# A change to a kernel

A Trainium2 kernel in raw Bass. Each change is traced through the code before it is run; then its result is given, and at the end why.

## The inputs

The reference program's inputs, by name, type and shape:

~~~text
x: float32 [32, 64, 128]
ctx_1024: float32 [32, 64, 128]
mask_Bx1x1xS2_bk0: bool [32, 1, 1, 64]
L0_xattn_Wq: float32 [128, 128]
L0_xattn_Wk: float32 [128, 128]
L0_xattn_Wv: float32 [128, 128]
L0_xattn_Wo: float32 [128, 128]
L0_ffn_router_w: float32 [16, 128]
L0_ffn_router_bias: float32 [16]
L0_ffn_up_proj: float32 [16, 128, 64]
L0_ffn_gate_proj: float32 [16, 128, 64]
L0_ffn_down_proj: float32 [16, 64, 128]
L0_ffn_sh_gate: float32 [128, 128]
L0_ffn_sh_up: float32 [128, 128]
L0_ffn_sh_down: float32 [128, 128]
~~~

## The kernel

This version passes the check below. Parts that the changes do not touch are left out, as marked.

~~~python
from contextlib import ExitStack
import numpy as np
import concourse.bass as bass
from concourse import mybir
F32 = mybir.dt.float32
F32R = mybir.dt.float32r
U8 = mybir.dt.uint8
U32 = mybir.dt.uint32
ALU = mybir.AluOpType
ACT = mybir.ActivationFunctionType
AX_X = mybir.AxisListType.X
P = 128
BATCHES, S, D = 32, 64, 128
HEADS, DK = 16, 8
TOKENS = BATCHES * S
TILES = TOKENS // P
BPT = P // S
HG = HEADS // 2
HQ = HG // 2
QROWS = HQ * DK
ROWS = BPT * QROWS
PAIRS = HEADS // 2
DV = DK + 1
PW = 32
EXPERTS, E_DIM = 16, 64
EPAIRS = EXPERTS // 2
UNITS = EPAIRS + 1
GT = 4
GROUPS = TILES // GT
GN = GT * P
SPREADS = 4
LN_EPS = 1e-5
W_MOE = 3 * UNITS * P
W_UNIT = 3 * P
W_STEP = W_MOE // TILES
SCORE_SCALE = float(DK) ** 0.5
def build_program(nc, x, ctx_nat, ctx_t, mask_row, mask_col, w_att, router_bias, w_moe, consts, out):
    stack = ExitStack()
    with stack:
        def sb(name, shape, dt=F32):
            return stack.enter_context(nc.sbuf_tensor(name, shape, dt))
        def sem(name):
            return stack.enter_context(nc.semaphore(name))
# ... lines 44 to 46 left out
        half_mask_sb = consts_sb[:, P + HQ:P + HQ + BPT]
        batch_mask_sb = consts_sb[:, P + HQ + BPT:P + HQ + 2 * BPT]
        iota_sb = consts_sb[:, P + HQ + 2 * BPT:]
        bias_sb = sb("bias_sb", [P, EXPERTS])
        w_att_sb = sb("w_att_sb", [P, 4 * D + EXPERTS])
        wq_sb, wk_sb, wv_sb, wo_sb = (w_att_sb[:, i * D:(i + 1) * D] for i in range(4))
        wr_sb = w_att_sb[:, 4 * D:]
        w_moe_sb = sb("w_moe_sb", [P, W_MOE])
        w_hi = sb("w_hi", [P, W_MOE], F32R)
        w_lo = sb("w_lo", [P, W_MOE], F32R)
# ... lines 57 to 66 left out
        valid_col = sb("valid_col", [P, TILES])
        share_key = sb("share_key", [P, BATCHES])
        valid_key = sb("valid_key", [P, BATCHES])
        half_sb = sb("half_sb", [P, P])
        n_valid = sb("n_valid", [P, BATCHES])
        inv_valid = sb("inv_valid", [P, BATCHES])
        inv_half = sb("inv_half", [P, BATCHES])
# ... lines 74 to 86 left out
        pause = sb("pause", [P, 8])
# ... lines 88 to 96 left out
        stats2 = [sb(f"stats2_{p}", [P, 6]) for p in range(2)]
        mv2 = [sb(f"mv2_{p}", [P, 2]) for p in range(2)]
        veps2 = [sb(f"veps2_{p}", [P, 1]) for p in range(2)]
        neg_mean2 = [sb(f"neg_mean2_{p}", [P, 1]) for p in range(2)]
        bias2 = [sb(f"bias2_{p}", [P, 1]) for p in range(2)]
        rstd2 = [sb(f"rstd2_{p}", [P, 1]) for p in range(2)]
        xn2 = [sb(f"xn2_{p}", [P, D]) for p in range(2)]
        xt2 = [sb(f"xt2_{p}", [P, P]) for p in range(2)]
        logit = [sb(f"logit{p}", [P, EXPERTS]) for p in range(2)]
        top_v = [sb(f"top_v{p}", [P, 8]) for p in range(2)]
        top_i = [sb(f"top_i{p}", [P, 8], U32) for p in range(2)]
        top_f = sb("top_f", [P, TILES, 2])
        gap = sb("gap", [P, TILES])
        half_tanh = sb("half_tanh", [P, TILES])
# ... lines 111 to 120 left out
        w_rows = nc.dram_tensor("w_rows", [2, EXPERTS, TILES // 2, P], F32).ap()
        banks = [stack.enter_context(nc.psum_tensor(f"bank{i}", [P, GN], F32)) for i in range(8)]
# ... lines 123 to 126 left out
        s_wproj = sem("s_wproj")
# ... lines 128 to 132 left out
        s_cnt = sem("s_cnt")
# ... lines 134 to 140 left out
        s_half = sem("s_half")
# ... lines 142 to 175 left out
        s_mv2 = sem("s_mv2")
        s_veps2 = sem("s_veps2")
        s_rstd2 = sem("s_rstd2")
        s_nmean2 = sem("s_nmean2")
        s_bias2 = sem("s_bias2")
        s_xn2 = sem("s_xn2")
        s_xt2 = sem("s_xt2")
        s_xt2_hi = sem("s_xt2_hi")
        s_xt2_lo = sem("s_xt2_lo")
        s_w_hi = sem("s_w_hi")
        s_w_lo = sem("s_w_lo")
        s_logit = sem("s_logit")
        s_logit_sb = sem("s_logit_sb")
        s_top_v = sem("s_top_v")
        s_top_i = sem("s_top_i")
        s_top_f = sem("s_top_f")
# ... lines 192 to 215 left out
        count_ps = banks[7]
        score_ps = banks[5:7]
# ... lines 218 to 220 left out
        at_ps, wo_ps, tail_ps = (bank[:, 0:P] for bank in banks[2:5])
        gate_ps = [banks[5], banks[7]]
        up_ps = [banks[6], banks[0]]
        ct_ps = [banks[2][:, (2 + h) * P:(3 + h) * P] for h in range(2)]
        moe_ps = banks[3]
        yt_ps = banks[4]
        yt_half = [banks[4], banks[1]]
        LEAD, TRAIL = -1, 3
        STEPS = 4
        def peel(step, t):
            step(t, t % 2, lambda lag: 0 <= t - lag < TILES)
        def pipeline(eng, step):
            for t in range(LEAD + 1, TILES):
                step(t, t % 2, lambda lag: 0 <= t - lag < TILES)
        def expert_slots(eng, slot, first):
            for m in range(first, UNITS):
                slot(0, m)
            with eng.Fori(0, GROUPS - 1) as i:
                for m in range(UNITS):
                    slot(i + 1, m)
            for m in range(2):
                slot(GROUPS, m)
        def exists(g, m, back=0):
            n = g * UNITS + m - back if isinstance(g, int) else 0
            return 0 <= n < GROUPS * UNITS
        def back_to_buffer(m):
            return {0: 1, 1: 3}.get(m, 2)
        def last_half(h):
            first = (GROUPS - 1) * GT + h * GT // 2
            return slice(first, first + GT // 2)
        def hid_pieces(g, m):
            last_unit = isinstance(g, int) and (g, m) == (GROUPS, 0)
            return [slice(h * GN // 2, (h + 1) * GN // 2) for h in range(2)] if last_unit else [slice(0, GN)]
        def wait_hid(eng, g, m):
            if m == 0:
                eng.wait_ge(s_hid_u, g * UNITS + 1)
            elif m > 0:
                eng.wait_ge(s_hid, g * EPAIRS + m)
            else:
                eng.wait_ge(s_hid, g * EPAIRS + (m + 1))
        def half_tiles(half):
            return slice(half * TILES // 2, (half + 1) * TILES // 2)
        def weigh_experts(ops, half):
            tiles = half_tiles(half)
            for k, dst in ((0, comb), (1, comb_b)):
                last = ops.tensor_tensor(dst[:, tiles, :], dst[:, tiles, :],
                                         w_top[:, tiles, k:k + 1].broadcast_to([P, TILES // 2, EXPERTS]), ALU.mult)
            last.then_inc(s_route[half], 1)
        def join_experts(eng, ops, half):
            tiles = half_tiles(half)
            eng.wait_ge(s_route[half], 1)
            ops.tensor_tensor(comb[:, tiles, :], comb[:, tiles, :], comb_b[:, tiles, :], ALU.add).then_inc(s_comb[half], 1)
        def w_slice(w, u, kind):
            c = (3 * u + kind) * P
            return w[:, c:c + P]
        block = stack.enter_context(nc.Block())
        @block.sync
        def _(sp):
            sp.dma_start(x_sb[:, 0:GT, :], x_view[:, 0:GT, :]).then_inc(s_x[0], 16)
            sp.dma_start(consts_sb[:, :], consts).then_inc(s_const, 16)
            for p in range(2):
                sp.dma_start(ctxt_sb[p][:, :], ctx_t[:, p * GN:(p + 1) * GN]).then_inc(s_ctxt[p], 16)
                sp.dma_start(ctx_sb[p][:, :, :], ctx_view[:, p * GT:(p + 1) * GT, :]).then_inc(s_ctx[p], 16)
                sp.dma_start(x_sb[:, (p + 1) * GT:(p + 2) * GT, :], x_view[:, (p + 1) * GT:(p + 2) * GT, :]).then_inc(s_x[p + 1], 16)
            sp.dma_start(x_sb[:, 3 * GT:, :], x_view[:, 3 * GT:, :]).then_inc(s_x[3], 16)
            for p in range(2):
                g = p + 2
                sp.wait_ge(s_ctxv, g - 1)
                sp.dma_start(ctx_sb[p][:, :, :], ctx_view[:, g * GT:(g + 1) * GT, :]).then_inc(s_ctx[p], 16)
                sp.wait_ge(s_v, g - 1)
                sp.dma_start(ctxt_sb[p][:, :], ctx_t[:, g * GN:(g + 1) * GN]).then_inc(s_ctxt[p], 16)
            sp.dma_start(w_moe_sb[:, :], w_moe).then_inc(s_wmoe, 16)
            def store_rows(half):
                sp.wait_ge(s_ct_sb, half + 1)
                sp.dma_start(w_rows[half].rearrange("e t k -> t e k"), comb_t[half][:, :]).then_inc(s_w_rows, 16)
            def spread_weights(n):
                g, pair = divmod(n, EPAIRS)
                if n >= SPREADS:
                    sp.wait_ge(s_hid, n - SPREADS + 1)
                for e in range(2):
                    rows = w_rows[g // 2, 2 * pair + e, (g % 2) * GT:(g % 2 + 1) * GT, :]
                    sp.dma_start(spread[n % SPREADS][e * E_DIM:(e + 1) * E_DIM, :],
                                 rows.rearrange("(o t) k -> o (t k)", o=1).broadcast_to([E_DIM, GN]))\
                        .then_inc(s_spread[n % SPREADS], 16)
            def store_result(n):
                sp.wait_ge(s_y, n + 1)
                tiles = slice(n * GT, (n + 1) * GT) if n < GROUPS - 1 else last_half(n - (GROUPS - 1))
                sp.dma_start(out_view[:, tiles, :], x_sb[:, tiles, :]).then_inc(s_out, 16)
            store_rows(0)
            sp.wait_ge(s_w_rows, 16)
            for n in range(GROUPS * EPAIRS):
                if n == EPAIRS + SPREADS:
                    store_rows(1)
                    sp.wait_ge(s_w_rows, 32)
                spread_weights(n)
                if n >= EPAIRS and n % EPAIRS == SPREADS + 1:
                    store_result(n // EPAIRS - 1)
            for n in range(GROUPS - 1, GROUPS + 1):
                store_result(n)
            sp.wait_ge(s_out, 16 * (GROUPS + 1))
        @block.gpsimd
        def _(pool):
            nc.gpsimd.memset(half_sb[:, :], 0.5).then_inc(s_half, 1)
            nc.gpsimd.memset(neg_half[:, :], -0.5).then_inc(s_half, 1)
            nc.gpsimd.memset(eps_sb[:, :], LN_EPS).then_inc(s_half, 1)
            nc.gpsimd.memset(v_all[:, TILES // 2:, :, :, :, :].rearrange("p t b j e d -> p (t b j e d)"), 0.0)\
                .then_inc(s_zero[1], 1)
            pool.wait_ge(s_half, 3)
            def rstd1_of(g):
                p = g % 2
                pool.wait_ge(s_mv1, g + 1)
                nc.gpsimd.tensor_tensor(veps1[p][:, :], mv1[p][:, :, 1], eps_sb[:, :], ALU.add).then_inc(s_veps1, 1)
                pool.wait_ge(s_veps1, g + 1)
                nc.gpsimd.tensor_tensor(rstd1[p][:, :], veps1[p][:, :], neg_half[:, :], ALU.pow).then_inc(s_rstd1, 1)
            def mix_of(g):
                mix = mix_all[:, g * GT:(g + 1) * GT, :]
                blk = mix.rearrange("p t (b s) -> p (t b) s", b=BPT)
                pool.wait_ge(s_mrow, g + 1)
                nc.gpsimd.tensor_tensor(
                    blk, blk,
                    inv_half[:, g * GT * BPT:(g + 1) * GT * BPT].rearrange("p (b o) -> p b o", o=1)
                    .broadcast_to([P, GT * BPT, S]), ALU.mult).then_inc(s_mean, 1)
                pool.wait_ge(s_mean, g + 1)
                nc.gpsimd.tensor_tensor(mix, mix, ident_sb.rearrange("p (o s) -> p o s", o=1).broadcast_to([P, GT, P]),
                                        ALU.add).then_inc(s_mix, 1)
            def q_block(t, p, first):
                if not first:
                    pool.wait_ge(s_score[1], t - 1)
                nc.gpsimd.tensor_tensor(
                    q_blk[p][:, :, :, :],
                    q_all[:, bass.ds(t, 1), :, :].rearrange("p o g (c s) -> p (o g) c s", c=1).broadcast_to([P, 2, BPT, S]),
                    batch_mask_sb.rearrange("p (o b e) -> p o b e", o=1, e=1).broadcast_to([P, 2, BPT, S]), ALU.mult)
            def k_blocks(t, p):
                nc.gpsimd.tensor_tensor(
                    k_blk[p][:, :, :, :],
                    k_all[:, bass.ds(t, 1), :, :].rearrange("p o j (h s) -> p (o j) h s", h=1).broadcast_to([P, 2, HQ, S]),
                    hmask_sb.rearrange("p (o h e) -> p o h e", o=1, e=1).broadcast_to([P, 2, HQ, S]),
                    ALU.mult).then_inc(s_blk, 1)
# ... lines 359 to 371 left out
            k_blocks(1, 1)
            pool.wait_ge(s_q_sb, GROUPS)
            pool.wait_ge(s_k_sb, GROUPS)
            LOW_WEIGHTS = ((0, 1, 2), (3, 4), (5, 6), (7, 8))
            def low_weights(u):
                cols = slice(u * W_UNIT, (u + 1) * W_UNIT)
                pool.wait_ge(s_w_hi, min(TILES, -(-(u + 1) * W_UNIT // W_STEP)))
                nc.gpsimd.tensor_tensor(w_lo[:, cols], w_moe_sb[:, cols], w_hi[:, cols].bitcast(F32),
                                        ALU.subtract).then_inc(s_w_lo, 1)
            def step(t, p, on):
                if on(-2):
                    q_block(t + 2, p, first=False)
                if on(2):
                    pool.wait_ge(s_mv2, t - 1)
                    nc.gpsimd.tensor_tensor(veps2[p][:, :], mv2[p][:, 1:2], eps_sb[:, 0:1], ALU.add).then_inc(s_veps2, 1)
                    pool.wait_ge(s_veps2, t - 1)
                    nc.gpsimd.tensor_tensor(rstd2[p][:, :], veps2[p][:, :], neg_half[:, 0:1],
                                            ALU.pow).then_inc(s_rstd2, 1)
                    pool.wait_ge(s_rstd2, t - 1)
                    pool.wait_ge(s_nmean2, t - 1)
                    nc.gpsimd.tensor_tensor(bias2[p][:, :], neg_mean2[p][:, :], rstd2[p][:, :], ALU.mult).then_inc(s_bias2, 1)
                if on(-2):
                    k_blocks(t + 2, p)
                elif t - (TILES - 2) < len(LOW_WEIGHTS):
                    for u in LOW_WEIGHTS[t - (TILES - 2)]:
                        low_weights(u)
                if on(2):
                    cols = bass.ds((t - 2) * P, P)
                    pool.wait_ge(s_xt2_hi, t - 1)
                    nc.gpsimd.tensor_tensor(xt2_lo[:, cols], xt2[p][:, :], xt2_hi[:, cols].bitcast(F32),
                                            ALU.subtract).then_inc(s_xt2_lo, 1)
            pipeline(pool, step)
            for t in range(TILES, TILES + TRAIL):
                peel(step, t)
            pool.wait_ge(s_w_top, 2)
            weigh_experts(nc.gpsimd, 1)
            join_experts(pool, nc.gpsimd, 1)
        @block.scalar
        def _(act):
            act.dma_start(mcol8[:, :], mask_col).then_inc(s_mask_col, 16)
            act.dma_start(mrow8[:, :], mask_row.broadcast_to([P, TOKENS])).then_inc(s_mask_row, 16)
            act.dma_start(w_att_sb[:, :], w_att).then_inc(s_wproj, 16)
            act.dma_start(bias_sb[:, :], router_bias.broadcast_to([P, EXPERTS])).then_inc(s_wproj, 16)
            def mask_row_of(g):
                nc.scalar.copy(mix_all[:, g * GT:(g + 1) * GT, :].rearrange("p t k -> p (t k)"),
                               mrow8[:, g * GN:(g + 1) * GN]).then_inc(s_mrow, 1)
            act.wait_ge(s_mask_row, 16)
            mask_row_of(0)
            act.wait_ge(s_vcol, 1)
            def mask_ctx(g):
                act.wait_ge(s_ctx[g % 2], 16 * (g // 2 + 1))
                if g >= 2:
                    act.wait_ge(s_cmix, g - 1)
                for i in range(GT):
                    last = nc.scalar.mul(ctxv_sb[g % 2][:, i, :], ctx_sb[g % 2][:, i, :],
                                         valid_col[:, g * GT + i:g * GT + i + 1])
                last.then_inc(s_ctxv, 1)
            def project(g, p):
                act.wait_ge(s_xt, g + 1)
                nc.scalar.copy(xt_sb[p][:, :], xt_ps[:, :]).then_inc(s_xt_sb, 1)
                if g + 1 < GROUPS:
                    mask_row_of(g + 1)
                act.wait_ge(s_cmix, g + 1)
                nc.scalar.copy(cmix_sb[p][:, :], cmix_ps[:, :]).then_inc(s_cmix_sb, 1)
                if g + 1 < GROUPS:
                    mask_ctx(g + 1)
                else:
                    peel(step, LEAD)
                act.wait_ge(s_q, g + 1)
                nc.scalar.copy(q_all[:, g * GT:(g + 1) * GT, :, :].rearrange("p t g s -> p g t s"),
                               q_ps[:, :].rearrange("p (g t s) -> p g t s", g=2, t=GT)).then_inc(s_q_sb, 1)
                act.wait_ge(s_k, g + 1)
                nc.scalar.copy(k_all[:, g * GT:(g + 1) * GT, :, :].rearrange("p t g s -> p g t s"),
                               k_ps[:, :].rearrange("p (g t s) -> p g t s", g=2, t=GT)).then_inc(s_k_sb, 1)
            mask_ctx(0)
            def step(t, p, on):
                q = 1 - p
                if isinstance(t, int) and t == TILES - 4:
                    tanh_of(0)
                if on(0):
                    cols = bass.ds(t * W_STEP, W_STEP)
                    nc.scalar.copy(w_hi[:, cols], w_moe_sb[:, cols]).then_inc(s_w_hi, 1)
                def transposed(h):
                    act.wait_ge(s_pt[h], t + 1)
                    nc.scalar.copy(prob_t[p][:, h * GT:(h + 1) * GT, :],
                                   pt_ps[h][:, :].rearrange("p (j q) -> p j q", q=P)).then_inc(s_pt_sb[h], 1)
                def exponentials(g):
                    act.wait_ge(s_sub[g], t + 2)
                    nc.scalar.activation(prob[q][:, g * GN:(g + 1) * GN], prob[q][:, g * GN:(g + 1) * GN], ACT.Exp,
                                         scale=SCORE_SCALE).then_inc(s_exp[g], 1)
                if on(0):
                    transposed(0)
                if on(2):
                    act.wait_ge(s_bias2, t - 1)
                    nc.scalar.activation(xn2[p][:, :], x_sb[:, bass.ds(t - 2, 1), :].rearrange("p o d -> p (o d)"),
                                         ACT.Identity, scale=rstd2[p][:, :], bias=bias2[p][:, :]).then_inc(s_xn2, 1)
                if on(1):
                    act.wait_ge(s_at, t)
                    nc.scalar.copy(att_t[q][:, :], at_ps[:, 0:P]).then_inc(s_at_sb, 1)
                if on(0):
                    transposed(1)
                if on(2):
                    act.wait_ge(s_xt2, t - 1)
                    cols = bass.ds((t - 2) * P, P)
                    nc.scalar.copy(xt2[p][:, :], tail_ps[:, 0:P])
                    nc.scalar.copy(xt2_hi[:, cols], tail_ps[:, 0:P]).then_inc(s_xt2_hi, 1)
                if on(-1):
                    exponentials(0)
                if on(0):
                    act.wait_ge(s_pvt, t + 1)
                    nc.scalar.copy(pvt_sb[:, :], pvt_ps).then_inc(s_pvt_sb, 1)
                if on(-1):
                    exponentials(1)
                if isinstance(t, int) and t == TILES - 1:
                    weights_to_sbuf(0)
            def tanh_of(half):
                tiles = slice(half * TILES // 2, (half + 1) * TILES // 2)
                act.wait_ge(s_top_f, (half + 1) * TILES // 2)
                nc.scalar.activation(half_tanh[:, tiles], gap[:, tiles], ACT.Tanh, scale=0.5).then_inc(s_tanh, 1)
            for g in range(GROUPS):
                project(g, g % 2)
            def silu(g, m):
                n, r = g * UNITS + m, m % 2
                act.wait_ge(s_gate, n + 1)
                if exists(g, m, back=2):
                    act.wait_ge(s_hid_u, n - back_to_buffer(m) + 1)
                nc.scalar.activation(sig[r][:, :], gate_ps[r][:, :], ACT.Silu).then_inc(s_sig, 1)
            def high_part(g, m):
                n, k = g * UNITS + m, (m - 1) % 3
                wait_hid(act, g, m - 1)
                if exists(g, m, back=4):
                    act.wait_ge(s_down, n - 3)
                for cols in hid_pieces(g, m):
                    nc.scalar.copy(hid_hi[k][:, cols], hid[k][:, cols]).then_inc(s_hid_hi, 1)
            def weights_to_sbuf(half):
                act.wait_ge(s_ct, half + 1)
                nc.scalar.copy(comb_t[half][:, :], ct_ps[half]).then_inc(s_ct_sb, 1)
            def slot(g, m):
                if m == 2 and exists(g, m, back=UNITS):
                    act.wait_ge(s_down, g * UNITS)
                    nc.scalar.copy(moe_t[:, :], moe_ps[:, :]).then_inc(s_moe_sb, 1)
                if exists(g, m):
                    silu(g, m)
                if exists(g, m, back=1):
                    high_part(g, m)
                if isinstance(g, int) and (g, m) == (0, UNITS - 1):
                    weights_to_sbuf(1)
# ... lines 519 to 535 left out
        def _(dve):
            def norm1(g, p):
                dve.wait_ge(s_x[g], 16)
                for i in range(GT):
                    nc.vector.bn_stats(stats1[p][:, i, :], x_sb[:, g * GT + i, :]).then_inc(s_stat1, 1)
                dve.wait_ge(s_stat1, (g + 1) * GT)
                for i in range(GT):
                    last = nc.vector.bn_aggr(mv1[p][:, i, :], stats1[p][:, i, :])
                last.then_inc(s_mv1, 1)
            def scale1(g, p):
                dve.wait_ge(s_mv1, g + 1)
                dve.wait_ge(s_rstd1, g + 1)
                if g >= 2:
                    dve.wait_ge(s_xt, g - 1)
                for i in range(GT):
                    last = nc.vector.tensor_scalar(xn[p][:, i, :], x_sb[:, g * GT + i, :], mv1[p][:, i, 0:1],
                                                   rstd1[p][:, i:i + 1], ALU.subtract, ALU.mult)
                last.then_inc(s_xn, 1)
# ... lines 554 to 556 left out
            dve.wait_ge(s_mask_col, 16)
            nc.vector.tensor_scalar(valid_key[:, :], mcol8[:, TILES:], -1.0, 1.0, ALU.mult, ALU.add).then_inc(s_valid, 1)
            nc.vector.tensor_scalar(valid_col[:, :], mcol8[:, 0:TILES], -1.0, 1.0, ALU.mult, ALU.add).then_inc(s_vcol, 1)
            dve.wait_ge(s_nvalid, 1)
            nc.vector.tensor_scalar(n_valid[:, :], count_ps[:, 0:BATCHES], 1.0, None, ALU.max).then_inc(s_cnt, 1)
            nc.vector.tensor_scalar(none_valid[:, :], count_ps[:, 0:BATCHES], 0.0, None, ALU.is_equal).then_inc(s_cnt, 1)
            dve.wait_ge(s_cnt, 2)
            nc.vector.reciprocal(inv_valid[:, :], n_valid[:, :]).then_inc(s_cnt, 1)
            nc.vector.tensor_tensor(share_key[:, :], valid_key[:, :], none_valid[:, :], ALU.add).then_inc(s_share, 1)
            dve.wait_ge(s_cnt, 3)
            dve.wait_ge(s_const, 16)
            nc.vector.tensor_tensor(
                inv_half[:, :].rearrange("p (t b) -> p t b", b=BPT), inv_valid[:, :].rearrange("p (t b) -> p t b", b=BPT),
                half_mask_sb.rearrange("p (o b) -> p o b", o=1).broadcast_to([P, TILES, BPT]), ALU.mult).then_inc(s_ihalf, 1)
            scale1(0, 0)
            dve.wait_ge(s_share, 1)
            for h in range(2):
                dve.wait_ge(s_zero[h], 1)
            for e in range(2):
                rows = slice(e * S, (e + 1) * S)
                nc.vector.tensor_copy(
                    v_all[rows, :, :, :, e, DK].rearrange("p t b j -> p (t b) j"),
                    share_key[rows, :].rearrange("p (c o) -> p c o", o=1).broadcast_to([S, BATCHES, PAIRS])).then_inc(s_vden, 1)
            def top_two(half):
                tiles = half_tiles(half)
                shape = [P, TILES // 2, EXPERTS]
                iota_bc = iota_sb.rearrange("p (o e) -> p o e", o=1).broadcast_to(shape)
                dve.wait_ge(s_top_f, (half + 1) * TILES // 2)
                for k, dst in ((0, comb), (1, comb_b)):
                    nc.vector.tensor_tensor(dst[:, tiles, :], iota_bc, top_f[:, tiles, k:k + 1].broadcast_to(shape),
                                            ALU.is_equal)
            def two_weights(half):
                dve.wait_ge(s_tanh, half + 1)
                for k, sign in ((0, -0.5), (1, 0.5)):
                    last = nc.vector.tensor_scalar(w_top[:, half_tiles(half), k], half_tanh[:, half_tiles(half)], sign, 0.5,
                                                   ALU.mult, ALU.add)
                last.then_inc(s_w_top, 1)
            def step(t, p, on):
                q = 1 - p
                if on(2):
                    x1 = x_sb[:, bass.ds(t - 2, 1), :].rearrange("p o d -> p (o d)")
                    dve.wait_ge(s_wo, t - 1)
                    nc.vector.tensor_tensor(x1, x1, wo_ps[:, 0:D], ALU.add).then_inc(s_x1, 1)
                if on(3):
                    dve.wait_ge(s_logit, t - 2)
                    nc.vector.tensor_tensor(logit[q][:, :], tail_ps[:, 0:EXPERTS], bias_sb[:, :],
                                            ALU.add).then_inc(s_logit_sb, 1)
                if on(2):
                    dve.wait_ge(s_x1, t - 1)
                    nc.vector.memset(pause[:, 4 + p:5 + p], 0.0)
                    nc.vector.bn_stats(stats2[p][:, :], x1).then_inc(s_stat2, 1)
                if on(3):
                    dve.wait_ge(s_logit_sb, t - 2)
                    nc.vector.memset(pause[:, q:q + 1], 0.0)
                    nc.vector.max(top_v[q][:, :], logit[q][:, :]).then_inc(s_top_v, 1)
                if on(2):
                    dve.wait_ge(s_stat2, t - 1)
                    nc.vector.memset(pause[:, 6 + p:7 + p], 0.0)
                    nc.vector.bn_aggr(mv2[p][:, :], stats2[p][:, :]).then_inc(s_mv2, 1)
                if on(3):
                    dve.wait_ge(s_top_v, t - 2)
                    nc.vector.memset(pause[:, 2 + q:3 + q], 0.0)
                    nc.vector.max_index(top_i[q][:, :], top_v[q][:, :], logit[q][:, :]).then_inc(s_top_i, 1)
                    tile = bass.ds(t - 3, 1)
                    nc.vector.tensor_tensor(gap[:, tile], top_v[q][:, 1:2], top_v[q][:, 0:1], ALU.subtract)
                if on(2):
                    dve.wait_ge(s_mv2, t - 1)
                    nc.vector.tensor_scalar(neg_mean2[p][:, :], mv2[p][:, 0:1], -1.0, None, ALU.mult).then_inc(s_nmean2, 1)
                if on(3):
                    dve.wait_ge(s_top_i, t - 2)
                    nc.vector.tensor_copy(top_f[:, tile, :].rearrange("p o k -> p (o k)"),
                                          top_i[q][:, 0:2]).then_inc(s_top_f, 1)
                def row_max(g):
                    dve.wait_ge(s_score[g], t + 2)
                    nc.vector.tensor_reduce(smax[q][:, g * HG:(g + 1) * HG],
                                            score_ps[g][:, :].rearrange("p (h s) -> p h s", s=S), AX_X,
                                            ALU.max).then_inc(s_max[g], 1)
                if on(-1):
                    row_max(0)
                if on(1):
# ... lines 637 to 640 left out
                    nc.vector.tensor_tensor(
                        att[q][:, :, :].rearrange("p (j e) d -> p j e d", e=2), pv[:, :, :, 0:DK],
                        inv_den[q][:, :].rearrange("p (j e o) -> p j e o", e=2, o=1).broadcast_to([P, PAIRS, 2, DK]),
                        ALU.mult).then_inc(s_att, 1)
                if on(-1):
                    for g in range(2):
# ... lines 647 to 678 left out
                last.then_inc(s_v_sb, 1)
                if g + 1 < GROUPS:
                    scale1(g + 1, 1 - p)
            dve.wait_ge(s_wproj, 32)
            def result(g):
                rows = x_sb[:, bass.ds(g * GT, GT), :]
                dve.wait_ge(s_yt, g + 1)
                nc.vector.tensor_tensor(rows, yt_ps[:, :].rearrange("p (t d) -> p t d", d=D), rows,
                                        ALU.add).then_inc(s_y, 1)
            def product(g, m):
                n, r = g * UNITS + m, m % 2
                dve.wait_ge(s_sig, n + 1)
                dve.wait_ge(s_up, n + 1)
                dst = hid_u[r] if m > 0 else hid[m % 3]
                nc.vector.tensor_tensor(dst[:, :], sig[r][:, :], up_ps[r][:, :], ALU.mult).then_inc(s_hid_u, 1)
            def low_part(g, m):
                n, k = g * UNITS + m, (m - 1) % 3
                if exists(g, m, back=4):
                    dve.wait_ge(s_down, n - 3)
                for h, cols in enumerate(hid_pieces(g, m)):
                    dve.wait_ge(s_hid_hi, n + h)
                    nc.vector.tensor_tensor(hid_lo[k][:, cols], hid[k][:, cols], hid_hi[k][:, cols].bitcast(F32),
                                            ALU.subtract).then_inc(s_hid_lo, 1)
            def weighted(g, m):
                n, r = g * UNITS + m, m % 2
                dve.wait_ge(s_hid_u, n + 1)
                k, turns = (m - 1) % SPREADS, EPAIRS // SPREADS
                dve.wait_ge(s_spread[k], (g * turns + (m - 1) // SPREADS + 1) * 32)
                nc.vector.tensor_tensor(hid[m % 3][:, :], hid_u[r][:, :], spread[k], ALU.mult).then_inc(s_hid, 1)
            def slot(g, m):
                if exists(g, m):
                    product(g, m)
                if exists(g, m, back=1):
                    low_part(g, m)
                if exists(g, m) and m > 0:
                    weighted(g, m)
                if m == 3 and exists(g, m, back=UNITS):
                    result(g - 1)
# ... lines 717 to 731 left out
            for h in range(2):
                rows = x_sb[:, last_half(h), :]
                dve.wait_ge(s_yt, GROUPS + h)
                nc.vector.tensor_tensor(rows, yt_half[h][:, 0:GN // 2].rearrange("p (t d) -> p t d", d=D), rows,
                                        ALU.add).then_inc(s_y, 1)
        @block.tensor
        def _(pe):
            def keep_busy(products):
                for _ in range(products):
                    nc.tensor.matmul(score_ps[0][:, 0:P], half_sb[:, :], half_sb[:, :], start=True, stop=True)
            pe.wait_ge(s_half, 1)
            keep_busy(9)
            pe.wait_ge(s_valid, 1)
            nc.tensor.matmul(count_ps[:, 0:BATCHES], half_sb[:, :], valid_key[:, :], start=True,
                             stop=True).then_inc(s_nvalid, 1)
            keep_busy(5)
            pe.wait_ge(s_const, 16)
            def project(g, p, first=False):
                if first:
                    pe.wait_ge(s_wproj, 32)
                pe.wait_ge(s_ctxt[p], 16 * (g // 2 + 1))
                if not first:
                    pe.wait_ge(s_v_sb, g)
                for i in range(GT):
                    last = nc.tensor.matmul(v_ps[:, i * P:(i + 1) * P], ctxt_sb[p][:, i * P:(i + 1) * P], wv_sb,
                                            start=True, stop=True)
                last.then_inc(s_v, 1)
                pe.wait_ge(s_xn, g + 1)
                if not first:
                    pe.wait_ge(s_xt_sb, g)
                for i in range(GT):
                    last = nc.tensor.transpose(xt_ps[:, i * P:(i + 1) * P], xn[p][:, i, :], ident_sb)
                last.then_inc(s_xt, 1)
                pe.wait_ge(s_ctxv, g + 1)
                pe.wait_ge(s_mix, g + 1)
                if not first:
                    pe.wait_ge(s_cmix_sb, g)
                for i in range(GT):
                    last = nc.tensor.matmul(cmix_ps[:, i * P:(i + 1) * P], ctxv_sb[p][:, i, :], mix_all[:, g * GT + i, :],
                                            start=True, stop=True)
                last.then_inc(s_cmix, 1)
                for w, src, have, dst, drained, made in ((wq_sb, xt_sb, s_xt_sb, q_ps, s_q_sb, s_q),
                                                        (wk_sb, cmix_sb, s_cmix_sb, k_ps, s_k_sb, s_k)):
                    pe.wait_ge(have, g + 1)
                    if not first:
                        pe.wait_ge(drained, g)
                    for j in range(2):
                        for hg in range(2):
                            for b in range(BPT):
                                row, head = hg * ROWS + b * QROWS, hg * HG + j * HQ
                                last = nc.tensor.matmul(
                                    dst[row:row + QROWS, j * GT * S:(j + 1) * GT * S], w[:, head * DK:(head + HQ) * DK],
                                    src[p][:, :].rearrange("p (t b s) -> p t b s", b=BPT, s=S)[:, :, b, :],
                                    start=True, stop=True, tile_position=(0, row))
                    last.then_inc(made, 1)
            def values_as_rows(t):
                pe.wait_ge(s_pvt_sb, t + 1)
                for g in range(2):
                    last = nc.tensor.transpose(pv_ps[:, g * P:(g + 1) * P], pvt_sb[:, g * P:(g + 1) * P], ident_sb)
                last.then_inc(s_pv, 1)
            def attention_transposed(t, p):
                pe.wait_ge(s_att, t + 1)
                nc.tensor.transpose(at_ps, att[p][:, :, :].rearrange("p h d -> p (h d)"), ident_sb).then_inc(s_at, 1)
            def output_projection(t, p):
                pe.wait_ge(s_at_sb, t + 1)
                nc.tensor.matmul(wo_ps, att_t[p][:, :], wo_sb, start=True, stop=True).then_inc(s_wo, 1)
            def norm_transposed(t, p):
                pe.wait_ge(s_xn2, t + 1)
                if not (isinstance(t, int) and t < 1):
                    pe.wait_ge(s_logit_sb, t)
                nc.tensor.transpose(tail_ps, xn2[p][:, :], ident_sb).then_inc(s_xt2, 1)
            def router(t, p):
                pe.wait_ge(s_xt2_hi, t + 1)
                nc.tensor.matmul(tail_ps[:, 0:EXPERTS], xt2[p][:, :], wr_sb, start=True, stop=True).then_inc(s_logit, 1)
            def step(t, p, on):
                q = 1 - p
                once = isinstance(t, int)
                def transposes(h):
                    pe.wait_ge(s_exp[h], t + 1)
                    for j in range(GT):
                        c = (h * GT + j) * P
                        last = nc.tensor.transpose(pt_ps[h][:, j * P:(j + 1) * P], prob[p][:, c:c + P], ident_sb)
                    last.then_inc(s_pt[h], 1)
                def values(h):
                    pe.wait_ge(s_pt_sb[h], t + 1)
                    for c in range(GT):
                        j = h * GT + c
                        for b in range(BPT):
                            last = nc.tensor.matmul(
                                pvt_ps[c * PW:c * PW + 2 * DV, h * P + b * S:h * P + (b + 1) * S],
                                v_all[:, t, b, j, :, :].rearrange("p e d -> p (e d)"),
                                prob_t[p][:, j, b * S:(b + 1) * S], start=True, stop=True, tile_position=(0, c * PW))
                    return last
# ... lines 825 to 874 left out
            def three_products(out, w_parts, moving_parts, start, stop):
                (wh, wl), (mh, ml) = w_parts, moving_parts
                for k, (w, moving) in enumerate(((wh, mh), (wh, ml), (wl, mh))):
                    last = nc.tensor.matmul(out, w, moving, start=start and k == 0, stop=stop and k == 2)
                return last
            def sums_as_rows():
                for k in range(GT):
                    last = nc.tensor.transpose(yt_ps[:, k * P:(k + 1) * P], moe_t[:, k * P:(k + 1) * P], ident_sb)
                last.then_inc(s_yt, 1)
            def weights_as_rows(half):
                pe.wait_ge(s_comb[half], 1)
                pe.wait_ge(s_at_sb, TILES - 1 + half)
                nc.tensor.transpose(ct_ps[half], comb[:, half_tiles(half), :].rearrange("p t e -> p (t e)"),
                                    ident_sb).then_inc(s_ct, 1)
            def gate(g, m):
                n, r = g * UNITS + m, m % 2
                if m == 0:
                    pe.wait_ge(s_xt2_lo, g * GT + GT)
                if isinstance(g, int):
                    pe.wait_ge(s_w_lo, m + 1)
                if exists(g, m, back=2):
                    pe.wait_ge(s_sig, n - back_to_buffer(m) + 1)
                three_products(gate_ps[r][:, :], (w_slice(w_hi, m, 0), w_slice(w_lo, m, 0)), x_parts(g),
                               True, True).then_inc(s_gate, 1)
            def up(g, m):
                n, r = g * UNITS + m, m % 2
                if exists(g, m, back=2):
                    pe.wait_ge(s_hid_u, n - back_to_buffer(m) + 1)
                three_products(up_ps[r][:, :], (w_slice(w_hi, m, 1), w_slice(w_lo, m, 1)), x_parts(g),
                               True, True).then_inc(s_up, 1)
            def x_parts(g):
                return xt2_hi[:, bass.ds(g * GN, GN)], xt2_lo[:, bass.ds(g * GN, GN)]
            def slot(g, m):
                if exists(g, m):
                    gate(g, m)
                    up(g, m)
                down(g, m)
                if isinstance(g, int) and (g, m) == (0, UNITS - 1):
                    weights_as_rows(1)
# ... lines 914 to 947 left out
            for h in range(2):
                pe.wait_ge(s_moe_sb, GROUPS + h)
                for k in range(GT // 2):
                    c = (h * GT // 2 + k) * P
                    last = nc.tensor.transpose(yt_half[h][:, k * P:(k + 1) * P], moe_t[:, c:c + P], ident_sb)
                last.then_inc(s_yt, 1)
def host_layout(inputs):
# ... lines 955 to 959 left out
    def pairs(w):
        return w.transpose(1, 0, 2).reshape(D, EPAIRS, P)
    gate = np.concatenate([a["L0_ffn_sh_gate"].T[:, None, :], pairs(a["L0_ffn_gate_proj"])], axis=1)
    up = np.concatenate([a["L0_ffn_sh_up"].T[:, None, :], pairs(a["L0_ffn_up_proj"])], axis=1)
    down = np.concatenate([a["L0_ffn_sh_down"].T[:, None, :],
                           a["L0_ffn_down_proj"].reshape(EPAIRS, P, D).transpose(1, 0, 2)], axis=1)
    w_moe = np.stack([gate, up, down], axis=2).reshape(P, W_MOE)
    w_att = np.concatenate([a["L0_xattn_" + w].T for w in ("Wq", "Wk", "Wv", "Wo")] + [a["L0_ffn_router_w"].T], axis=1)
    ident = np.eye(P, dtype=np.float32)
    row = np.arange(P)
    head_mask = (row[:, None] % QROWS // DK == np.arange(HQ)[None, :]).astype(np.float32)
    batch_mask = (row[:, None] % ROWS // QROWS == np.arange(BPT)[None, :]).astype(np.float32)
    half_mask = (np.arange(P)[:, None] // S == np.arange(2)[None, :]).astype(np.float32)
    iota = np.tile(np.arange(EXPERTS, dtype=np.float32), (P, 1))
    return {
        "x": c(a["x"].reshape(TOKENS, D)), "ctx_nat": c(ctx), "ctx_t": c(ctx.T),
        "mask_row": c(mask.reshape(1, TOKENS)),
        "mask_col": c(np.concatenate([mask.reshape(TILES, P).T, np.concatenate([key_rows, key_rows], axis=0)], axis=1)),
        "w_att": c(w_att), "router_bias": c(a["L0_ffn_router_bias"].reshape(1, EXPERTS)), "w_moe": c(w_moe),
        "consts": c(np.concatenate([ident, head_mask, half_mask, batch_mask, iota], axis=1)),
    }
def kernel(**inputs):
    import concourse.bacc as bacc
    from concourse.bass_utils import run_bass_kernel_spmd
    nc = bacc.Bacc("TRN2", target_bir_lowering=False, num_devices=1)
    arrays = host_layout(inputs)
    args = {n: nc.dram_tensor(n, a.shape, mybir.dt.from_np(a.dtype), kind="ExternalInput").ap()
            for n, a in arrays.items()}
    out = nc.dram_tensor("out", (TOKENS, D), F32, kind="ExternalOutput").ap()
    build_program(nc, out=out, **args)
    r = run_bass_kernel_spmd(nc, [arrays], core_ids=[0])
    return r.results[0]["out"].reshape(BATCHES, S, D)
~~~

## The check

Each version is built for the chip and then run in the instruction-level simulator with its race detector on. The run must end, and the outputs must be finite and agree with the reference within bounds. A version can fail by a data race, a semaphore race, a deadlock, NaN or inf, wrong values, a read of memory that it has not written, or a refusal by the build. The simulator fills memory that was never written with NaN and refuses most reads of bytes that still belong to an earlier tile.

## Change 1, to the kernel above

~~~diff
--- before.py
+++ after.py
@@ -34,7 +34,7 @@
 W_UNIT = 3 * P
 W_STEP = W_MOE // TILES
 SCORE_SCALE = float(DK) ** 0.5
-def build_program(nc, x, ctx_nat, ctx_t, mask_row, mask_col, w_att, router_bias, w_moe, consts, out):
+def build_program(nc, x, ctx_nat, ctx_t, mask_row, mask_col, w_att, w_moe, consts, out):
     stack = ExitStack()
     with stack:
         def sb(name, shape, dt=F32):
@@ -47,10 +47,9 @@
         half_mask_sb = consts_sb[:, P + HQ:P + HQ + BPT]
         batch_mask_sb = consts_sb[:, P + HQ + BPT:P + HQ + 2 * BPT]
         iota_sb = consts_sb[:, P + HQ + 2 * BPT:]
-        bias_sb = sb("bias_sb", [P, EXPERTS])
-        w_att_sb = sb("w_att_sb", [P, 4 * D + EXPERTS])
+        w_att_sb = sb("w_att_sb", [P, 4 * D + 2 * EXPERTS])
         wq_sb, wk_sb, wv_sb, wo_sb = (w_att_sb[:, i * D:(i + 1) * D] for i in range(4))
-        wr_sb = w_att_sb[:, 4 * D:]
+        wr_sb, bias_row_sb = (w_att_sb[:, 4 * D + i * EXPERTS:4 * D + (i + 1) * EXPERTS] for i in range(2))
         w_moe_sb = sb("w_moe_sb", [P, W_MOE])
         w_hi = sb("w_hi", [P, W_MOE], F32R)
         w_lo = sb("w_lo", [P, W_MOE], F32R)
@@ -67,7 +66,7 @@
         valid_col = sb("valid_col", [P, TILES])
         share_key = sb("share_key", [P, BATCHES])
         valid_key = sb("valid_key", [P, BATCHES])
-        half_sb = sb("half_sb", [P, P])
+        ones_sb = sb("ones_sb", [P, P])
         n_valid = sb("n_valid", [P, BATCHES])
         inv_valid = sb("inv_valid", [P, BATCHES])
         inv_half = sb("inv_half", [P, BATCHES])
@@ -97,14 +96,12 @@
         stats2 = [sb(f"stats2_{p}", [P, 6]) for p in range(2)]
         mv2 = [sb(f"mv2_{p}", [P, 2]) for p in range(2)]
         veps2 = [sb(f"veps2_{p}", [P, 1]) for p in range(2)]
-        neg_mean2 = [sb(f"neg_mean2_{p}", [P, 1]) for p in range(2)]
         bias2 = [sb(f"bias2_{p}", [P, 1]) for p in range(2)]
         rstd2 = [sb(f"rstd2_{p}", [P, 1]) for p in range(2)]
         xn2 = [sb(f"xn2_{p}", [P, D]) for p in range(2)]
         xt2 = [sb(f"xt2_{p}", [P, P]) for p in range(2)]
-        logit = [sb(f"logit{p}", [P, EXPERTS]) for p in range(2)]
-        top_v = [sb(f"top_v{p}", [P, 8]) for p in range(2)]
-        top_i = [sb(f"top_i{p}", [P, 8], U32) for p in range(2)]
+        top_v = sb("top_v", [P, TILES, 8])
+        top_i = sb("top_i", [P, TILES, 8], U32)
         top_f = sb("top_f", [P, TILES, 2])
         gap = sb("gap", [P, TILES])
         half_tanh = sb("half_tanh", [P, TILES])
@@ -176,7 +173,6 @@
         s_mv2 = sem("s_mv2")
         s_veps2 = sem("s_veps2")
         s_rstd2 = sem("s_rstd2")
-        s_nmean2 = sem("s_nmean2")
         s_bias2 = sem("s_bias2")
         s_xn2 = sem("s_xn2")
         s_xt2 = sem("s_xt2")
@@ -185,7 +181,6 @@
         s_w_hi = sem("s_w_hi")
         s_w_lo = sem("s_w_lo")
         s_logit = sem("s_logit")
-        s_logit_sb = sem("s_logit_sb")
         s_top_v = sem("s_top_v")
         s_top_i = sem("s_top_i")
         s_top_f = sem("s_top_f")
@@ -221,6 +216,7 @@
         at_ps, wo_ps, tail_ps = (bank[:, 0:P] for bank in banks[2:5])
         gate_ps = [banks[5], banks[7]]
         up_ps = [banks[6], banks[0]]
+        logit_ps = banks[4][:, P:P + EXPERTS]
         ct_ps = [banks[2][:, (2 + h) * P:(3 + h) * P] for h in range(2)]
         moe_ps = banks[3]
         yt_ps = banks[4]
@@ -320,7 +316,7 @@
             sp.wait_ge(s_out, 16 * (GROUPS + 1))
         @block.gpsimd
         def _(pool):
-            nc.gpsimd.memset(half_sb[:, :], 0.5).then_inc(s_half, 1)
+            nc.gpsimd.memset(ones_sb[:, :], 1.0).then_inc(s_half, 1)
             nc.gpsimd.memset(neg_half[:, :], -0.5).then_inc(s_half, 1)
             nc.gpsimd.memset(eps_sb[:, :], LN_EPS).then_inc(s_half, 1)
             nc.gpsimd.memset(v_all[:, TILES // 2:, :, :, :, :].rearrange("p t b j e d -> p (t b j e d)"), 0.0)\
@@ -388,8 +384,8 @@
                     nc.gpsimd.tensor_tensor(rstd2[p][:, :], veps2[p][:, :], neg_half[:, 0:1],
                                             ALU.pow).then_inc(s_rstd2, 1)
                     pool.wait_ge(s_rstd2, t - 1)
-                    pool.wait_ge(s_nmean2, t - 1)
-                    nc.gpsimd.tensor_tensor(bias2[p][:, :], neg_mean2[p][:, :], rstd2[p][:, :], ALU.mult).then_inc(s_bias2, 1)
+                    nc.gpsimd.tensor_scalar(bias2[p][:, :], mv2[p][:, 0:1], rstd2[p][:, :], -1.0, ALU.mult,
+                                            ALU.mult).then_inc(s_bias2, 1)
                 if on(-2):
                     k_blocks(t + 2, p)
                 elif t - (TILES - 2) < len(LOW_WEIGHTS):
@@ -411,7 +407,6 @@
             act.dma_start(mcol8[:, :], mask_col).then_inc(s_mask_col, 16)
             act.dma_start(mrow8[:, :], mask_row.broadcast_to([P, TOKENS])).then_inc(s_mask_row, 16)
             act.dma_start(w_att_sb[:, :], w_att).then_inc(s_wproj, 16)
-            act.dma_start(bias_sb[:, :], router_bias.broadcast_to([P, EXPERTS])).then_inc(s_wproj, 16)
             def mask_row_of(g):
                 nc.scalar.copy(mix_all[:, g * GT:(g + 1) * GT, :].rearrange("p t k -> p (t k)"),
                                mrow8[:, g * GN:(g + 1) * GN]).then_inc(s_mrow, 1)
@@ -486,7 +481,7 @@
                     weights_to_sbuf(0)
             def tanh_of(half):
                 tiles = slice(half * TILES // 2, (half + 1) * TILES // 2)
-                act.wait_ge(s_top_f, (half + 1) * TILES // 2)
+                act.wait_ge(s_top_f, (half + 1) * GROUPS // 2)
                 nc.scalar.activation(half_tanh[:, tiles], gap[:, tiles], ACT.Tanh, scale=0.5).then_inc(s_tanh, 1)
             for g in range(GROUPS):
                 project(g, g % 2)
@@ -558,7 +553,7 @@
             nc.vector.tensor_scalar(valid_key[:, :], mcol8[:, TILES:], -1.0, 1.0, ALU.mult, ALU.add).then_inc(s_valid, 1)
             nc.vector.tensor_scalar(valid_col[:, :], mcol8[:, 0:TILES], -1.0, 1.0, ALU.mult, ALU.add).then_inc(s_vcol, 1)
             dve.wait_ge(s_nvalid, 1)
-            nc.vector.tensor_scalar(n_valid[:, :], count_ps[:, 0:BATCHES], 1.0, None, ALU.max).then_inc(s_cnt, 1)
+            nc.vector.tensor_scalar(n_valid[:, :], count_ps[:, 0:BATCHES], 0.5, 1.0, ALU.mult, ALU.max).then_inc(s_cnt, 1)
             nc.vector.tensor_scalar(none_valid[:, :], count_ps[:, 0:BATCHES], 0.0, None, ALU.is_equal).then_inc(s_cnt, 1)
             dve.wait_ge(s_cnt, 2)
             nc.vector.reciprocal(inv_valid[:, :], n_valid[:, :]).then_inc(s_cnt, 1)
@@ -581,7 +576,7 @@
                 tiles = half_tiles(half)
                 shape = [P, TILES // 2, EXPERTS]
                 iota_bc = iota_sb.rearrange("p (o e) -> p o e", o=1).broadcast_to(shape)
-                dve.wait_ge(s_top_f, (half + 1) * TILES // 2)
+                dve.wait_ge(s_top_f, (half + 1) * GROUPS // 2)
                 for k, dst in ((0, comb), (1, comb_b)):
                     nc.vector.tensor_tensor(dst[:, tiles, :], iota_bc, top_f[:, tiles, k:k + 1].broadcast_to(shape),
                                             ALU.is_equal)
@@ -599,33 +594,24 @@
                     nc.vector.tensor_tensor(x1, x1, wo_ps[:, 0:D], ALU.add).then_inc(s_x1, 1)
                 if on(3):
                     dve.wait_ge(s_logit, t - 2)
-                    nc.vector.tensor_tensor(logit[q][:, :], tail_ps[:, 0:EXPERTS], bias_sb[:, :],
-                                            ALU.add).then_inc(s_logit_sb, 1)
+                    nc.vector.max(top_v[:, t - 3, :], logit_ps).then_inc(s_top_v, 1)
                 if on(2):
                     dve.wait_ge(s_x1, t - 1)
                     nc.vector.memset(pause[:, 4 + p:5 + p], 0.0)
                     nc.vector.bn_stats(stats2[p][:, :], x1).then_inc(s_stat2, 1)
                 if on(3):
-                    dve.wait_ge(s_logit_sb, t - 2)
-                    nc.vector.memset(pause[:, q:q + 1], 0.0)
-                    nc.vector.max(top_v[q][:, :], logit[q][:, :]).then_inc(s_top_v, 1)
+                    dve.wait_ge(s_top_v, t - 2)
+                    nc.vector.memset(pause[:, 2 + q:3 + q], 0.0)
+                    nc.vector.max_index(top_i[:, t - 3, :], top_v[:, t - 3, :], logit_ps).then_inc(s_top_i, 1)
                 if on(2):
                     dve.wait_ge(s_stat2, t - 1)
                     nc.vector.memset(pause[:, 6 + p:7 + p], 0.0)
                     nc.vector.bn_aggr(mv2[p][:, :], stats2[p][:, :]).then_inc(s_mv2, 1)
-                if on(3):
-                    dve.wait_ge(s_top_v, t - 2)
-                    nc.vector.memset(pause[:, 2 + q:3 + q], 0.0)
-                    nc.vector.max_index(top_i[q][:, :], top_v[q][:, :], logit[q][:, :]).then_inc(s_top_i, 1)
-                    tile = bass.ds(t - 3, 1)
-                    nc.vector.tensor_tensor(gap[:, tile], top_v[q][:, 1:2], top_v[q][:, 0:1], ALU.subtract)
-                if on(2):
-                    dve.wait_ge(s_mv2, t - 1)
-                    nc.vector.tensor_scalar(neg_mean2[p][:, :], mv2[p][:, 0:1], -1.0, None, ALU.mult).then_inc(s_nmean2, 1)
-                if on(3):
+                if on(3) and (t - 2) % GT == 0:
+                    tiles = slice(t - 2 - GT, t - 2)
+                    nc.vector.tensor_tensor(gap[:, tiles], top_v[:, tiles, 1], top_v[:, tiles, 0], ALU.subtract)
                     dve.wait_ge(s_top_i, t - 2)
-                    nc.vector.tensor_copy(top_f[:, tile, :].rearrange("p o k -> p (o k)"),
-                                          top_i[q][:, 0:2]).then_inc(s_top_f, 1)
+                    nc.vector.tensor_copy(top_f[:, tiles, :], top_i[:, tiles, 0:2]).then_inc(s_top_f, 1)
                 def row_max(g):
                     dve.wait_ge(s_score[g], t + 2)
                     nc.vector.tensor_reduce(smax[q][:, g * HG:(g + 1) * HG],
@@ -679,7 +665,6 @@
                 last.then_inc(s_v_sb, 1)
                 if g + 1 < GROUPS:
                     scale1(g + 1, 1 - p)
-            dve.wait_ge(s_wproj, 32)
             def result(g):
                 rows = x_sb[:, bass.ds(g * GT, GT), :]
                 dve.wait_ge(s_yt, g + 1)
@@ -738,17 +723,17 @@
         def _(pe):
             def keep_busy(products):
                 for _ in range(products):
-                    nc.tensor.matmul(score_ps[0][:, 0:P], half_sb[:, :], half_sb[:, :], start=True, stop=True)
+                    nc.tensor.matmul(score_ps[0][:, 0:P], ones_sb[:, :], ones_sb[:, :], start=True, stop=True)
             pe.wait_ge(s_half, 1)
             keep_busy(9)
             pe.wait_ge(s_valid, 1)
-            nc.tensor.matmul(count_ps[:, 0:BATCHES], half_sb[:, :], valid_key[:, :], start=True,
+            nc.tensor.matmul(count_ps[:, 0:BATCHES], ones_sb[:, :], valid_key[:, :], start=True,
                              stop=True).then_inc(s_nvalid, 1)
             keep_busy(5)
             pe.wait_ge(s_const, 16)
             def project(g, p, first=False):
                 if first:
-                    pe.wait_ge(s_wproj, 32)
+                    pe.wait_ge(s_wproj, 16)
                 pe.wait_ge(s_ctxt[p], 16 * (g // 2 + 1))
                 if not first:
                     pe.wait_ge(s_v_sb, g)
@@ -798,11 +783,12 @@
             def norm_transposed(t, p):
                 pe.wait_ge(s_xn2, t + 1)
                 if not (isinstance(t, int) and t < 1):
-                    pe.wait_ge(s_logit_sb, t)
+                    pe.wait_ge(s_top_i, t)
                 nc.tensor.transpose(tail_ps, xn2[p][:, :], ident_sb).then_inc(s_xt2, 1)
             def router(t, p):
                 pe.wait_ge(s_xt2_hi, t + 1)
-                nc.tensor.matmul(tail_ps[:, 0:EXPERTS], xt2[p][:, :], wr_sb, start=True, stop=True).then_inc(s_logit, 1)
+                nc.tensor.matmul(logit_ps, ones_sb[:, :], bias_row_sb, start=True, stop=False)
+                nc.tensor.matmul(logit_ps, xt2[p][:, :], wr_sb, start=False, stop=True).then_inc(s_logit, 1)
             def step(t, p, on):
                 q = 1 - p
                 once = isinstance(t, int)
@@ -964,7 +950,9 @@
     down = np.concatenate([a["L0_ffn_sh_down"].T[:, None, :],
                            a["L0_ffn_down_proj"].reshape(EPAIRS, P, D).transpose(1, 0, 2)], axis=1)
     w_moe = np.stack([gate, up, down], axis=2).reshape(P, W_MOE)
-    w_att = np.concatenate([a["L0_xattn_" + w].T for w in ("Wq", "Wk", "Wv", "Wo")] + [a["L0_ffn_router_w"].T], axis=1)
+    bias_row = np.zeros((P, EXPERTS), np.float32)
+    bias_row[0] = a["L0_ffn_router_bias"].reshape(EXPERTS)
+    w_att = np.concatenate([a["L0_xattn_" + w].T for w in ("Wq", "Wk", "Wv", "Wo")] + [a["L0_ffn_router_w"].T, bias_row], axis=1)
     ident = np.eye(P, dtype=np.float32)
     row = np.arange(P)
     head_mask = (row[:, None] % QROWS // DK == np.arange(HQ)[None, :]).astype(np.float32)
@@ -975,7 +963,7 @@
         "x": c(a["x"].reshape(TOKENS, D)), "ctx_nat": c(ctx), "ctx_t": c(ctx.T),
         "mask_row": c(mask.reshape(1, TOKENS)),
         "mask_col": c(np.concatenate([mask.reshape(TILES, P).T, np.concatenate([key_rows, key_rows], axis=0)], axis=1)),
-        "w_att": c(w_att), "router_bias": c(a["L0_ffn_router_bias"].reshape(1, EXPERTS)), "w_moe": c(w_moe),
+        "w_att": c(w_att), "w_moe": c(w_moe),
         "consts": c(np.concatenate([ident, head_mask, half_mask, batch_mask, iota], axis=1)),
     }
 def kernel(**inputs):
~~~

### Trace

1. The hunks, in order.
- The signature drops `router_bias`.
- `bias_sb` goes. `w_att_sb` becomes 544 columns wide, with `wr_sb` and `bias_row_sb` as slices.
- `half_sb` becomes `ones_sb`.
- `neg_mean2` and `logit` go. `top_v` and `top_i` become one buffer each over all tiles.
- Semaphores `s_nmean2` and `s_logit_sb` go.
- `logit_ps` is bank 4, columns 128 to 143.
- The gpsimd memset writes 1.0, and `bias2` becomes a `tensor_scalar`.
- The bias DMA goes, so `s_wproj` totals 16.
- The `s_top_f` thresholds become `(half + 1) * GROUPS // 2`.
- `n_valid` gains a factor of 0.5.
- The vector step reads logits from PSUM and batches `gap` and `top_f` per four tiles.
- The tensor engine waits on `s_top_i`, and the router becomes two matmuls.
- The host adds `bias_row` and drops one array.

2. Weights and host. 4·128 + 2·16 = 544 columns in both `w_att_sb` and the host concatenation. The slices are 512:528 for the router and 528:544 for the bias, in the order `[router_w.T, bias_row]`. All 128 rows of `bias_row` come from `np.zeros`, so nothing there is unwritten. The host dictionary and the signature lose the same key. One DMA increments `s_wproj` by 16, and `pe.wait_ge(s_wproj, 16)` stands before the first projection and so before every router matmul. The vector engine's removed wait of 32 guarded only `bias_sb`, which is gone.

3. Counting. Does the factor two matter? `mask_col` carries `key_rows` twice along partitions, so a sum with ones gives twice the valid count. `tensor_scalar(..., 0.5, 1.0, ALU.mult, ALU.max)` halves it, then clamps at 1, which matches the old value. `none_valid` compares with 0, which scaling leaves alone. `keep_busy` writes finite products into `score_ps[0]`, as before. `ones_sb` is written under that name by the first gpsimd memset, and the tensor engine waits `s_half` ≥ 1.

4. The `bias2` instruction. It computes mean × rstd × -1, equal to the old negated mean times rstd. All its operands are SBUF, so the PSUM ban on GpSimd does not arise. `mv2` is covered by `pool.wait_ge(s_mv2, t - 1)` and `rstd2` by `pool.wait_ge(s_rstd2, t - 1)`.
Could `bn_aggr` overwrite `mv2[p]` while gpsimd still reads its mean? At vector step 4, tile 2 rewrites `mv2[0]`, last used for tile 0. Earlier in that step stands `dve.wait_ge(s_logit, 2)`, meaning router(1) is done. That needed `s_xt2_hi` ≥ 2, then `xn2` of tile 1, then `s_bias2` ≥ 2, so both `bias2` instructions had completed. Step 10 gives `s_logit` ≥ 8 and hence `s_bias2` ≥ 8, against a buffer last used for tile 6, the seventh. The last, step 17, needs 15, against tile 13, the fourteenth. Steps 2 and 3 are first uses. Ordered.

5. The router in PSUM. The first matmul has `start=True`, `stop=False`; the second has `start=False`. In the Trainium skill's PSUM page, a first matmul clears written-bits over the whole bank and sets them on its output columns, and a later unflagged matmul adds where they are set. Both write the same 128 × 16 region back to back on one engine, with no transpose between them, so the second adds. The first product is the sum over k of ones[k,m]·bias[k,e] = bias[e]; the result is bias plus logits. The cleared bits also cover `tail_ps`, but it holds a finished transpose whose data stays.

6. Bank 4 exclusion. The same page makes two engines on one bank and quadrant a collision even in disjoint columns, so all accesses count.
- The transpose into `tail_ps` is followed by the two scalar copies; `s_xt2_hi` is attached to the second, on a FIFO engine.
- `router` waits `s_xt2_hi` ≥ t+1 before writing.
- The vector `max` waits `s_logit`. `max_index` waits `s_top_v` ≥ t-2.
- The next transpose waits `s_top_i` ≥ t. Transpose 1 needs 1 (`max_index` of tile 0), transpose 8 needs 8, transpose 15 needs 15.

Since `max_index` itself waited for `max`, the `s_top_i` wait covers both reads. Router(t) follows that transpose on the tensor queue, so `logit_ps` is not overwritten early.
After the last tile, does `yt_ps` in bank 4 overwrite `logit_ps` too soon? `weights_as_rows(1)` at slot (0, 8) waits `s_comb[1]`, which follows `s_w_top` ≥ 2, tanh of half 1 and `s_top_f` ≥ 4, after the last `max_index`. A group's sums can be transposed only after its last `down`, and `s_moe_sb` guards them. The exact place of that call is left out.

7. Deadlock from the later release. The transpose used to wait for an early vector add; it now waits for `max_index`. Between `max` and `max_index` stand waits on `s_x1` and `s_top_v`, both raised by the vector engine's own earlier instructions. No cross-engine wait is inserted, so a new cycle cannot form there. `bn_aggr` follows `max_index`, whose inputs do not depend on the current tile's `bn_aggr`.

8. Vector operands. `max` reads 16 fp32 values per partition from PSUM and writes 8 to SBUF. `max_index` has one PSUM input and one SBUF input, so the limit of one PSUM tensor input is met. Its read of `top_v` follows a semaphore wait, which that engine's page names as one cure for a stale read after its own write.

9. Batches of four. `pipeline` is a Python `range` and the remaining steps use integers, so `(t - 2) % GT` is decided at build time. It holds at t = 6, 10, 14, 18 with slices 0:4, 4:8, 8:12, 12:16; all 16 tiles are covered. At t = 6, `s_top_v` ≥ 4 was already waited, so `gap` reads four written rows; `s_top_i` ≥ 4 precedes the `top_f` copy. Shapes are [128, 4] and [128, 4, 2].
Total `s_top_f` is 4, and the waits are 2 and 4. `tanh_of(0)` at scalar step 12 needs vector step 10, which is also where tile 7 used to satisfy the old wait of 8. `gap` carries no increment, but the copy behind it does, on a strict FIFO queue. `top_v` and `top_i` never recycle, so no overwrite needs a guard.

10. Remaining names. No printed line still uses `half_sb`, `logit`, `neg_mean2` or `bias_sb` after the hunks. SBUF growth is about 0.8 KiB per partition, less what was removed.

11. Forecast. No fault was found. The riskiest new access is the vector read of `logit_ps` beside the next write of `tail_ps` in bank 4; `pe.wait_ge(s_top_i, t)` closes it. The accumulation of bias and logits should hold, and the version should pass. What remains open is how left-out lines use bank 4.

Verdict before the run: it passes the check (chance of passing: 87 in 100).

### Result

The version passed the check. It also gave the right result on a Trainium2 chip.

## Why change 1 passed

A near version failed with a data race:

~~~text
PsumBankConflict: PSUM bank conflict (core 0): PE WRITE(bank4) and the earlier Activation READ(bank4) both use PSUM bank 4, partitions 0-31, and nothing orders them: the earlier instruction is Activation instruction #61 and engine PE is only synchronized with Activation instructions through #59.
Prior Instruction I-526 : ACT TensorCopy out=[dt.float32r@xt2_hi_set:[[2048, 128], [1, 128]]] in=[dt.float32@bank4_set:[[512, 128], [1, 128]]]  update:S[s_xt2_hi]++1
[cut]
~~~

From that version to this one:

~~~diff
--- before.py
+++ after.py
@@ -787,6 +787,6 @@
                 nc.tensor.transpose(tail_ps, xn2[p][:, :], ident_sb).then_inc(s_xt2, 1)
             def router(t, p):
+                pe.wait_ge(s_xt2_hi, t + 1)
                 nc.tensor.matmul(logit_ps, ones_sb[:, :], bias_row_sb, start=True, stop=False)
-                pe.wait_ge(s_xt2_hi, t + 1)
                 nc.tensor.matmul(logit_ps, xt2[p][:, :], wr_sb, start=False, stop=True).then_inc(s_logit, 1)
             def step(t, p, on):
~~~

One place that could break was `router`, where the change adds a second matmul in front of the old one. `logit_ps` is `banks[4][:, P:P + EXPERTS]` and `tail_ps` is the first 128 columns of the same bank. After each transpose into `tail_ps` the scalar engine reads it twice, into `xt2` and `xt2_hi`; the second copy raises `s_xt2_hi`. `pe.wait_ge(s_xt2_hi, t + 1)` stands before both matmuls, so neither write meets those reads.

The near version put the bias matmul before that wait. It needs only `ones_sb` and `bias_row_sb`, so its data looked ready, but its output is in bank 4. The message names exactly this: PE WRITE(bank4) against I-526, the copy into `xt2_hi_set`, Activation instruction #61, with PE synchronized only through #59. Columns 0 to 127 and 128 to 143 do not overlap. The rule, in the message and on the Trainium skill's PSUM page, goes by bank and partitions: disjoint columns of one bank and quadrant still collide. The message lists partitions 0-31.

On the vector side `pe.wait_ge(s_top_i, t)` keeps the next transpose behind `max` and `max_index`; removing it was not run.

The trace in hindsight. The forecast was right. Step 6 decided it: it treated all accesses to bank 4 as conflicting, "even in disjoint columns", and quoted that `router` waits `s_xt2_hi` before writing. Step 11 named another access as the riskiest, the vector read of `logit_ps`, which `pe.wait_ge(s_top_i, t)` closes; the near run shows that the `s_xt2_hi` wait was needed before the first matmul.

Step 10 is false in "about 0.8 KiB per partition, less what was removed". Added are 64 bytes in `w_att_sb` and 512 each for `top_v` and `top_i`, 1088 in all; removed are 328, so the net growth is 760 bytes.

The place of the `yt_ps` transposes and the vector engine's `step` calls rested on left-out lines. The pass settles the open doubt about left-out uses of bank 4 for the simulator; the chip's right result is a separate observation.

To carry over. When a new matmul is added to a PSUM bank that another engine still reads, check that the wait for those reads stands before the first write to the bank, even if that matmul's operands are constant and its columns are disjoint.
